# A change to a kernel

A Trainium2 kernel in raw Bass. Each change is traced through the code before it is run; then its result is given, and at the end why.

## The inputs

From the reference program:

~~~python
kernel_name = 'mk_sandwich_d2_jaxref_r8_e8e8c6'
~~~

The reference program's inputs, by name, type and shape:

~~~text
L0_attn_x: float32 [4, 512, 256]
L0_attn_W_in: float32 [1156, 256]
L0_attn_conv_w: float32 [640, 4]
L0_attn_conv_b: float32 [640]
L0_attn_A_log: float32 [4]
L0_attn_dt_bias: float32 [4]
L0_attn_D: float32 [4]
L0_attn_W_out: float32 [256, 512]
L0_ffn_W1: float32 [1024, 256]
L0_ffn_W2: float32 [256, 1024]
L0_ffn_W3: float32 [1024, 256]
L1_attn_memory: float32 [256, 128]
L1_attn_Wq: float32 [1024, 256]
L1_attn_Wk: float32 [1024, 128]
L1_attn_Wv: float32 [1024, 128]
L1_attn_Wo: float32 [256, 1024]
L1_attn_log_beta: float32 [8]
L1_attn_g_state: float32 [256]
L1_attn_b_state: float32 [256]
L1_attn_g_mem: float32 [128]
L1_attn_b_mem: float32 [128]
L1_ffn_ln1_w: float32 [256]
L1_ffn_ln2_w: float32 [256]
L1_ffn_kv_d_w: float32 [256, 64]
L1_ffn_q_d_w: float32 [256, 64]
L1_ffn_k_u_w: float32 [64, 128]
L1_ffn_v_u_w: float32 [64, 256]
L1_ffn_q_u_w: float32 [64, 128]
L1_ffn_rope_k_w: float32 [256, 128]
L1_ffn_rope_q_w: float32 [64, 128]
L1_ffn_o_w: float32 [256, 256]
L1_ffn_sh_gate: float32 [256, 128]
L1_ffn_sh_up: float32 [256, 128]
L1_ffn_sh_down: float32 [128, 256]
L1_ffn_r_gate: float32 [7, 256, 128]
L1_ffn_r_up: float32 [7, 256, 128]
L1_ffn_r_down: float32 [7, 128, 256]
L1_ffn_router_w: float32 [256, 7]
L1_ffn_router_b: float32 [7]
~~~

## The kernel

This version passes the check below. Parts that the changes do not touch are left out, as marked.

~~~python
from contextlib import ExitStack
import numpy as np
import concourse.bass as bass
from concourse import mybir
F32 = mybir.dt.float32
BF16 = mybir.dt.bfloat16
ALU = mybir.AluOpType
ACT = mybir.ActivationFunctionType
AX = mybir.AxisListType
P = 128
B, S, D = 4, 512, 256
TPB = S // P
TILES = B * TPB
# ... lines 14 to 24 left out
NHA, HDA, LAT = 16, 16, 64
NG = 4
NEXP, NR, INTER = 8, 7, 128
EPS = 1e-5
EPS_SSM = 1.1920929e-07
MASKED = -1e30
VEC = {}
_at = 0
for _name, _n in (("dt_bias", NH0), ("A_log", NH0), ("skip", NH0), ("conv_w", CJ * DCONV), ("conv_b", CJ),
                  ("log_beta", NHM), ("g_state", KD), ("b_state", KD), ("g_mem", 1), ("b_mem", 1),
                  ("ln1_w", KD), ("ln2_w", KD), ("router_b", NR)):
    VEC[_name] = (_at, _at + _n)
    _at += _n
NVEC = _at
def at(i, per, n):
    return i * per + n
def norm_stats(dve, src, stats, mv):
# ... lines 42 to 60 stand in the diff
            pool.memset(T["eps"][:], EPS)
            pool.memset(T["eps_ssm"][:], EPS_SSM)
def load_experts_block(nc, T, dram):
    with nc.Block() as block:
        @block.sync
# ... lines 66 to 72 stand in the diff
        def sb(name, shape, dt=F32):
            return ctx.enter_context(nc.sbuf_tensor(name, shape, dt))
        def sem(name):
            return ctx.enter_context(nc.semaphore(name))
        bank = [ctx.enter_context(nc.psum_tensor(f"m_bank{i}", [P, 512], F32)) for i in range(8)]
        stats = sb("m_stats", [P, TPB, 6])
        mv = sb("m_mv", [P, TPB, 2])
        var_eps = sb("m_var_eps", [P, TPB])
        rstd = sb("m_rstd", [P, TPB])
        xn = sb("m_xn", [P, TPB, D])
        xnT = sb("m_xnT", [P, KD, S])
        conv_in = sb("m_conv_in", [P, CJ, S + DCONV - 1])
        conv = sb("m_conv", [P, CJ, S])
        zs = sb("m_zs", [P, TPB, DI])
        neg_a = sb("m_neg_a", [P, NH0])
        dt_raw = sb("m_dt_raw", [P, TPB, NH0])
        nabs = sb("m_nabs", [P, TPB * NH0])
# ... lines 90 to 126 left out
        mv_ready, rstd_ready, xn_ready = sem("m_mv_ready"), sem("m_rstd_ready"), sem("m_xn_ready")
        xnT_in_psum, xnT_ready = sem("m_xnT_in_psum"), sem("m_xnT_ready")
        proj_done, conv_in_ready, conv_ready, silu_ready = (sem("m_" + n) for n in (
            "proj_done", "conv_in_ready", "conv_ready", "silu_ready"))
        dt_done, z_done, z_ready = sem("m_dt_done"), sem("m_z_done"), sem("m_z_ready")
        a_ready, nabs_ready, expn_ready, dA_ready = (sem("m_" + n) for n in (
            "a_ready", "nabs_ready", "expn_ready", "dA_ready"))
        xt_in_psum, xt_ready, bc_in_psum, cb_ready, cs_done, seg_ready, exp_ready = (sem("m_" + n) for n in (
            "xt_in_psum", "xt_ready", "bc_in_psum", "cb_ready", "cs_done", "seg_ready", "exp_ready"))
        xd_ready, xds_ready, W_ready, y_done, st_done, state_ready, yv_ready = (sem("m_" + n) for n in (
            "xd_ready", "xds_ready", "W_ready", "y_done", "st_done", "state_ready", "yv_ready"))
        ms_ready, rms_ready, yz_ready, yzT_in_psum, yzT_ready, o_done, omv_ready, ors_ready, x_ready = (
            sem("m_" + n) for n in ("ms_ready", "rms_ready", "yz_ready", "yzT_in_psum", "yzT_ready", "o_done",
                                    "omv_ready", "ors_ready", "x_ready"))
        block = ctx.enter_context(nc.Block())
        def tap(j, k):
            n = P if j < NH0 else DS
# ... lines 144 to 157 stand in the diff
                for t in range(TPB):
                    last = dve.bn_aggr(mv[:, t, :], stats[:, t, :])
                last.then_inc(mv_ready, 1)
            def normed_rows(b):
                dve.wait_ge(rstd_ready, at(b, 1, 1))
                for t in range(TPB):
                    last = dve.tensor_scalar(xn[:, t, :], X[:, b * TPB + t, :], mv[:, t, 0:1], rstd[:, t:t + 1],
                                             ALU.subtract, ALU.mult)
                last.then_inc(xn_ready, 1)
            def steps_and_conv(b):
                dve.memset(state[:], 0.0)
                dve.wait_ge(dt_done, at(b, 1, 1))
                dve.tensor_tensor(dt_raw[:], bank[0][:, 0:TPB * NH0].rearrange("p (t h) -> p t h", h=NH0),
                                  col("dt_bias").unsqueeze(1).to_broadcast([P, TPB, NH0]), ALU.add)
                dve.drain()
                raw = dt_raw[:].rearrange("p t h -> p (t h)")
                dve.scalar_tensor_tensor(nabs[:], raw, -1.0, raw, ALU.mult, ALU.min).then_inc(nabs_ready, 1)
# ... lines 175 to 193 left out
                dve.tensor_tensor(dA[:].rearrange("p (t h) -> p t h", h=NH0), dt[:],
                                  neg_a[:].unsqueeze(1).to_broadcast([P, TPB, NH0]), ALU.mult)
# ... lines 196 to 206 left out
            def chunks(b, more):
                def chunk_sums(t):
# ... lines 209 to 213 left out
                    dve.tensor_tensor(CBm[:], bank[3][:, P:2 * P], tri[:], ALU.mult).then_inc(cb_ready, 1)
                    dve.wait_ge(cs_done, c)
                    dve.tensor_tensor(diag[:], cs, ident[:].unsqueeze(1).to_broadcast([P, NH0, P]), ALU.mult)
                    dve.drain()
                    dve.tensor_reduce(cs_k[:], diag[:], AX.X, ALU.add)
# ... lines 219 to 246 left out
                def chunk_out(t):
# ... lines 248 to 250 left out
                    dve.tensor_tensor(X[:, b * TPB + t, :], X[:, b * TPB + t, :], onorm[:], ALU.add).then_inc(x_ready, 1)
# ... lines 252 to 254 left out
                for t in range(TPB):
                    chunk_state(t)
                    if t + 1 < TPB:
                        chunk_weights(t + 1)
                    if t + 2 < TPB:
                        chunk_sums(t + 2)
                    if t:
                        chunk_stats(t - 1)
                    if more and t == TPB - 1:
                        row_stats(b + 1)
                    chunk_gate(t)
                    if t:
                        chunk_out(t - 1)
                if more:
                    normed_rows(b + 1)
                chunk_stats(TPB - 1)
                chunk_out(TPB - 1)
                if more:
# ... lines 273 to 278 stand in the diff
            chunks(B - 1, False)
# ... lines 280 to 286 stand in the diff
                pool.drain()
                pool.tensor_tensor(rstd[:], var_eps[:], T["half_neg"][:, 0:TPB], ALU.pow).then_inc(rstd_ready, 1)
            def chunks(b, more):
                pool.wait_ge(dA_ready, at(b, 1, 1))
                four = lambda ap: ap.rearrange("p (h q) -> p h q", h=NH0)
                def chunk_inputs(t, between=None):
                    c = at(b, TPB, t + 1)
                    x4 = four(xt[:, t % 2, :])
                    pool.wait_ge(xt_ready, c)
                    if t >= 2:
                        pool.wait_ge(st_done, at(b, TPB, t - 1))
                        pool.wait_ge(yv_ready, at(b, TPB, t - 1))
                    pool.tensor_tensor(four(xd[:, t % 2, :]), x4, heads(dt[:, t, :]), ALU.mult).then_inc(xd_ready, 1)
                    pool.tensor_tensor(four(skip[:, t % 2, :]), x4, heads(skip_h), ALU.mult)
                    if between is not None:
                        out_rstd(between)
                    pool.wait_ge(exp_ready, c)
                    pool.tensor_tensor(dst[:], el[:], dt[:, t, :], ALU.mult)
# ... lines 305 to 309 left out
                    pool.wait_ge(omv_ready, at(b, TPB, t + 1))
                    pool.tensor_tensor(ove[:], omv[:, 1:2], T["eps"][:, 0:1], ALU.add)
                    pool.drain()
                    pool.tensor_tensor(ors[:], ove[:], T["half_neg"][:, 0:1], ALU.pow).then_inc(ors_ready, 1)
                chunk_inputs(0)
                chunk_inputs(1)
                for t in range(TPB):
                    pool.wait_ge(ms_ready, at(b, TPB, t + 1))
                    pool.tensor_tensor(ms_eps[:], ms[:], T["eps_ssm"][:, 0:1], ALU.add)
                    pool.drain()
                    pool.tensor_tensor(rms[:], ms_eps[:], T["half_neg"][:, 0:1], ALU.pow).then_inc(rms_ready, 1)
                    before = t - 1 if t else None
                    if t + 2 < TPB:
                        chunk_inputs(t + 2, before)
                    elif t:
                        out_rstd(before)
                if more:
# ... lines 327 to 333 stand in the diff
                o = to[:].rearrange("p (g two h) d -> p g two (h d)", two=2, h=span)
                pool.tensor_tensor(o[:, :, 0, :], a[:, :, 0, :], a[:, :, 1, :], ALU.add)
                pool.tensor_tensor(o[:, :, 1, :], a[:, :, 0, :], a[:, :, 1, :], ALU.subtract)
                pool.drain()
                src, to, span = to, src, 2 * span
            with pool.Fori(0, B - 1) as b:
                chunks(b, True)
# ... lines 341 to 347 stand in the diff
                for k in range(KD):
                    last = act.activation(xnT[:, k, :], bank[k][:], ACT.Copy)
                last.then_inc(xnT_ready, 1)
            def conv_and_gates(b):
                act.wait_ge(nabs_ready, at(b, 1, 1))
                act.activation(expn[:], nabs[:], ACT.Exp).then_inc(expn_ready, 1)
                for j in range(CJ):
                    n = P if j < NH0 else DS
                    act.wait_ge(proj_done, at(b, CJ, j + 1))
                    act.activation(conv_in[0:n, j, DCONV - 1:], bank[2 + j][0:n, :], ACT.Copy)
                    act.activation(conv[0:n, j, :], bank[2 + j][0:n, :], ACT.Identity, scale=tap(j, DCONV - 1),
                                   bias=vec[0:n, VEC["conv_b"][0] + j:VEC["conv_b"][0] + j + 1]).then_inc(conv_in_ready, 1)
                for t in range(TPB):
                    act.wait_ge(z_done, at(b, TPB, t + 1))
                    act.activation(zs[:, t, :], bank[1 + t][:], ACT.Silu).then_inc(z_ready, 1)
                for j in range(CJ):
                    n = P if j < NH0 else DS
# ... lines 365 to 388 left out
                chunk_inputs(0)
                chunk_inputs(1)
                for t in range(TPB):
                    act.wait_ge(yv_ready, at(b, TPB, t + 1))
                    act.activation(ysq[:], yv[:], ACT.Square, scale=float(DI) ** -0.5, accum_out=ms[:]).then_inc(ms_ready, 1)
                    if t:
                        chunk_columns(t - 1)
                    if t + 2 < TPB:
                        chunk_inputs(t + 2)
                chunk_columns(TPB - 1)
                if more:
                    columns(b + 1)
                    conv_and_gates(b + 1)
            columns(0)
            conv_and_gates(0)
            with act.Fori(0, B - 1) as b:
                chunks(b, True)
# ... lines 406 to 412 stand in the diff
                    for t in range(TPB):
                        last = pe.transpose(bank[k][:, t * P:(t + 1) * P], xn[:, t, k * P:(k + 1) * P], ident[:])
                last.then_inc(xnT_in_psum, 1)
            def projections(b, first):
                pe.wait_ge(xnT_ready, at(b, 1, 1))
                for t in range(TPB):
                    for k in range(KD):
                        last = pe.matmul(bank[0][:, t * NH0:(t + 1) * NH0], xnT[:, k, t * P:(t + 1) * P],
                                         w_in[:, k, WIN - NH0:WIN], start=k == 0, stop=k == KD - 1)
                last.then_inc(dt_done, 1)
                for j in range(CJ):
                    n = P if j < NH0 else DS
                    c0 = DI + j * P if j < NH0 else 2 * DI + (j - NH0) * DS
                    if not first and 2 + j in last_reader:
                        pe.wait_ge(last_reader[2 + j], at(b, TPB, 0))
                    for k in range(KD):
                        last = pe.matmul(bank[2 + j][0:n, :], w_in[:, k, c0:c0 + n], xnT[:, k, :], start=k == 0,
                                         stop=k == KD - 1)
                    last.then_inc(proj_done, 1)
                for t in range(TPB):
                    if t:
                        pe.wait_ge(conv_in_ready, at(b, CJ, t))
                    for k in range(KD):
                        last = pe.matmul(bank[1 + t][:], xnT[:, k, t * P:(t + 1) * P], w_in[:, k, 0:DI], start=k == 0,
                                         stop=k == KD - 1)
                    last.then_inc(z_done, 1)
            def chunks(b, more):
                def chunk_front(t):
                    cols = slice(t * P, (t + 1) * P)
# ... lines 442 to 446 left out
                    for h in range(NH0):
                        last = pe.transpose(bank[2][:, h * P:(h + 1) * P], conv[:, h, cols], ident[:])
                    last.then_inc(xt_in_psum, 1)
                    pe.transpose(bank[3][:, 0:DS], conv[0:DS, NH0, cols], ident[0:DS, 0:DS])
                    pe.matmul(bank[3][:, P:2 * P], conv[0:DS, NH0, cols], conv[0:DS, NH0 + 1, cols], start=True,
                              stop=True).then_inc(bc_in_psum, 1)
                    for h in range(NH0):
                        last = pe.matmul(bank[t % 2][:, h * P:(h + 1) * P], dA_rep[:, t * NH0 + h, :], tri[:],
# ... lines 455 to 469 left out
                def chunk_columns(t):
# ... lines 471 to 473 left out
                    for n in range(DI // P):
                        last = pe.transpose(bank[6][:, n * P:(n + 1) * P], yz[:, n * P:(n + 1) * P], ident[:])
                    last.then_inc(yzT_in_psum, 1)
                def chunk_out(t):
# ... lines 478 to 480 left out
                    for n in range(DI // P):
                        last = pe.matmul(bank[7][:, 0:D], yzT[:, n, :], w_out[:, n, :], start=n == 0,
# ... lines 483 to 485 left out
                pe.wait_ge(z_ready, at(b, TPB, TPB))
                pe.wait_ge(dA_ready, at(b, 1, 1))
                chunk_front(0)
                chunk_front(1)
                for t in range(TPB):
                    chunk_scan(t)
                    if t:
                        chunk_columns(t - 1)
                    if t + 2 < TPB:
                        chunk_front(t + 2)
                    if t:
                        chunk_out(t - 1)
                chunk_columns(TPB - 1)
                if more:
                    columns(b + 1)
                chunk_out(TPB - 1)
                if more:
# ... lines 503 to 508 stand in the diff
            chunks(B - 1, False)
def ffn_block(nc, T):
    X, ident, w1, w3, fly, had = (T[n] for n in ("X", "ident", "w1", "w3", "fly", "had"))
    with ExitStack() as ctx:
        def sb(name, shape, dt=F32):
            return ctx.enter_context(nc.sbuf_tensor(name, shape, dt))
        def sem(name):
            return ctx.enter_context(nc.semaphore(name))
        bank = [ctx.enter_context(nc.psum_tensor(f"f_bank{i}", [P, 512], F32)) for i in range(8)]
        stats = sb("f_stats", [P, TPB, 6])
        mv = sb("f_mv", [P, TPB, 2])
        var_eps = sb("f_var_eps", [P, TPB])
        rstd = sb("f_rstd", [P, TPB])
        xn = sb("f_xn", [P, TPB, D])
        xnT = sb("f_xnT", [P, KD, S])
        w2h = sb("f_w2h", [P, HT, D])
        act_gate = sb("f_act_gate", [P, 2, S])
# ... lines 526 to 532 left out
        mv_ready, rstd_ready, xn_ready = sem("f_mv_ready"), sem("f_rstd_ready"), sem("f_xn_ready")
# ... lines 534 to 538 left out
        block = ctx.enter_context(nc.Block())
        @block.gpsimd
        def _(pool):
            def row_rstd(g):
                pool.wait_ge(mv_ready, at(g, 1, 1))
                pool.tensor_tensor(var_eps[:], mv[:, :, 1], T["eps"][:, 0:TPB], ALU.add)
                pool.drain()
                pool.tensor_tensor(rstd[:], var_eps[:], T["half_neg"][:, 0:TPB], ALU.pow).then_inc(rstd_ready, 1)
            def group(g, final):
                if not final:
                    row_rstd(g + 1)
                for t in range(TPB):
                    pool.wait_ge(omv_ready, at(g, TPB, t + 1))
                    pool.tensor_tensor(ove[:, t:t + 1], omv[:, t, 1:2], T["eps"][:, 0:1], ALU.add)
                    pool.drain()
                    pool.tensor_tensor(ors[:, t:t + 1], ove[:, t:t + 1], T["half_neg"][:, 0:1],
                                       ALU.pow).then_inc(ors_ready, 1)
            row_rstd(0)
            with pool.Fori(0, B - 1) as g:
                group(g, False)
            group(B - 1, True)
        def normalise(dve, g):
            for t in range(TPB):
                dve.bn_stats(stats[:, t, :], X[:, g * TPB + t, :])
# ... lines 563 to 567 left out
            for t in range(TPB):
                last = dve.tensor_scalar(xn[:, t, :], X[:, g * TPB + t, :], mv[:, t, 0:1], rstd[:, t:t + 1],
                                         ALU.subtract, ALU.mult)
            last.then_inc(xn_ready, 1)
        @block.vector
        def _(dve):
            def group(g, final):
                for j in range(HT):
                    dve.wait_ge(up_done, at(g, HT, j + 1))
                    dve.wait_ge(gate_ready, at(g, HT, j + 1))
                    dve.tensor_tensor(hidden[:, j, :], bank[UP + j % 2][:], act_gate[:, j % 2, :],
                                      ALU.mult).then_inc(hidden_ready, 1)
                if not final:
                    normalise(dve, g + 1)
                for t in range(TPB):
                    dve.wait_ge(o_done, at(g, TPB, t + 1))
                    out = bank[OUT + t % 2][:, 0:D]
                    norm_stats(dve, out, ostats[:], omv[:, t, :]).then_inc(omv_ready, 1)
                    dve.wait_ge(ors_ready, at(g, TPB, t + 1))
                    dve.tensor_scalar(onorm[:, t % 2, :], out, omv[:, t, 0:1], ors[:, t:t + 1], ALU.subtract, ALU.mult)
                    dve.drain()
                    dve.tensor_tensor(X[:, g * TPB + t, :], X[:, g * TPB + t, :], onorm[:, t % 2, :],
                                      ALU.add).then_inc(x_ready, 1)
            normalise(dve, 0)
            with dve.Fori(0, B - 1) as g:
                group(g, False)
            group(B - 1, True)
        @block.scalar
        def _(act):
            def rows_out():
                for k in range(KD):
                    last = act.activation(xnT[:, k, :], bank[ROWS + k][:], ACT.Copy)
                last.then_inc(xnT_ready, 1)
            def group(g, final):
                for j in range(HT):
                    act.wait_ge(gate_done, at(g, HT, j + 1))
                    if j >= 2:
                        act.wait_ge(hidden_ready, at(g, HT, j - 1))
                    act.activation(act_gate[:, j % 2, :], bank[GATE + j % 2][:], ACT.Silu).then_inc(gate_ready, 1)
                if not final:
                    act.wait_ge(xnT_in_psum, at(g, 1, 2))
                    rows_out()
            for j in range(HT // 2):
                act.wait_ge(had_done, j + 1)
                act.activation(w2h[:, 2 * j:2 * j + 2, :], bank[j][:], ACT.Copy,
                               scale=float(HID) ** -0.5).then_inc(w2h_ready, 1)
            act.wait_ge(xnT_in_psum, 1)
            rows_out()
            with act.Fori(0, B - 1) as g:
                group(g, False)
            group(B - 1, True)
        @block.tensor
        def _(pe):
            def transposes(g):
                pe.wait_ge(xn_ready, at(g, 1, 1))
                for k in range(KD):
                    for t in range(TPB):
                        last = pe.transpose(bank[ROWS + k][:, t * P:(t + 1) * P], xn[:, t, k * P:(k + 1) * P], ident[:])
                last.then_inc(xnT_in_psum, 1)
            def group(g, final):
                pe.wait_ge(xnT_ready, at(g, 1, 1))
                for j in range(HT):
                    hs = slice(j * P, (j + 1) * P)
# ... lines 631 to 653 left out
            with pe.Fori(0, B - 1) as g:
                group(g, False)
            group(B - 1, True)
def memory_weights_block(nc, T):
    memory, wq, wk, wv, wo, ident, vec, G1, G2, G3 = (T[n] for n in (
        "memory", "wq", "wk", "wv", "wo", "ident", "vec", "G1", "G2", "G3"))
    col = lambda name: vec[:, VEC[name][0]:VEC[name][1]]
    with ExitStack() as ctx:
        def sb(name, shape, dt=F32):
            return ctx.enter_context(nc.sbuf_tensor(name, shape, dt))
        def sem(name):
            return ctx.enter_context(nc.semaphore(name))
# ... lines 666 to 680 left out
        block = ctx.enter_context(nc.Block())
        @block.vector
        def _(dve):
            dve.wait_ge(T["s_mem"], 16 * len(LOAD_MEM))
            for r in range(KN):
                dve.bn_stats(stats[:, r, :], memory[:, r, :])
            dve.drain()
            for r in range(KN):
                last = dve.bn_aggr(mv[:, r, :], stats[:, r, :])
            last.then_inc(mv_ready, 1)
            dve.wait_ge(rstd_ready, 1)
            for r in range(KN):
                last = dve.tensor_scalar(mn[:, r, :], memory[:, r, :], mv[:, r, 0:1], rstd[:, r:r + 1], ALU.subtract,
                                         ALU.mult)
            last.then_inc(mn_ready, 1)
            dve.wait_ge(beta_ready, 1)
            dve.tensor_scalar(beta[:], beta[:], 0.5, None, ALU.mult).then_inc(half_beta, 1)
            for j in range(NHM // 2):
                dve.wait_ge(kv_done, 2 * j + 2)
                dve.tensor_copy(VT[:, 2 * j:2 * j + 2, :], bank[2 * j + 1][:]).then_inc(vt_ready, 1)
            for n, (G, h) in enumerate(products):
                if n % 2:
                    dve.wait_ge(g_done, n + 1)
                    dve.tensor_copy(G[:, h, :, :], bank[n % 8][:]).then_inc(dve_out, 1)
        @block.gpsimd
        def _(pool):
            pool.wait_ge(mv_ready, 1)
            pool.tensor_tensor(var_eps[:], mv[:, :, 1], T["eps"][:, 0:KN], ALU.add)
            pool.drain()
            pool.tensor_tensor(rstd[:], var_eps[:], T["half_neg"][:, 0:KN], ALU.pow).then_inc(rstd_ready, 1)
            for t in range(TPB):
                pool.memset(T["V"][:, t, :, :], 0.0)
            for name in ("QP", "QA"):
                pool.memset(T[name][:], 0.0)
        @block.scalar
        def _(act):
            act.activation(beta[:], col("log_beta"), ACT.Exp).then_inc(beta_ready, 1)
            act.wait_ge(mnT_in_psum, 1)
            act.activation(mnT[:], bank[0][:, 0:NMEM], ACT.Identity, scale=col("g_mem"),
                           bias=col("b_mem")).then_inc(mnT_ready, 1)
            act.wait_ge(half_beta, 1)
            for j in range(NHM // 2):
                act.wait_ge(kv_done, 2 * j + 1)
                for i in range(2):
                    last = act.activation(KT[:, 2 * j + i, :], bank[2 * j][:, i * NMEM:(i + 1) * NMEM], ACT.Copy,
                                          scale=beta[:, 2 * j + i:2 * j + i + 1])
                last.then_inc(kt_ready, 1)
            for n, (G, h) in enumerate(products):
                if n % 2 == 0:
                    act.wait_ge(g_done, n + 1)
                    act.activation(G[:, h, :, :], bank[n % 8][:], ACT.Copy).then_inc(act_out, 1)
        @block.tensor
        def _(pe):
            pe.wait_ge(mn_ready, 1)
            for r in range(KN):
                last = pe.transpose(bank[0][:, r * P:(r + 1) * P], mn[:, r, :], ident[:])
            last.then_inc(mnT_in_psum, 1)
            pe.wait_ge(mnT_ready, 1)
            for j in range(NHM // 2):
                for w, b in ((wk, 2 * j), (wv, 2 * j + 1)):
                    for i in range(2):
                        h = 2 * j + i
                        last = pe.matmul(bank[b][:, i * NMEM:(i + 1) * NMEM], w[:, h * P:(h + 1) * P], mnT[:],
                                         start=True, stop=True)
                    last.then_inc(kv_done, 1)
            pe.wait_ge(kt_ready, NHM // 2)
            pe.wait_ge(vt_ready, NHM // 2)
            for n, (G, h) in enumerate(products):
                if n >= 8:
                    pe.wait_ge(dve_out if n % 2 else act_out, (n - 8) // 2 + 1)
                for piece in range(2):
                    lhs = (wq if G is G1 else VT)[:, h, piece * P:(piece + 1) * P]
                    rhs = wo[:, h, :] if G is G3 else KT[:, h, :]
                    last = pe.matmul(bank[n % 8][:, piece * NMEM:(piece + 1) * NMEM], lhs, rhs, start=True, stop=True)
                last.then_inc(g_done, 1)
# ... lines 756 to 780 left out
class Turn:
    def __init__(self, order, i, stages):
        self.order, self.i, self.stages = order, i, stages
    def events(self, kinds):
        for _, stage, kind, j, s, k in self.order:
            if kind in kinds:
                yield stage, kind, j, s, k
    def count(self, stage, kinds, key, of_kind):
        total = before = 0
        for _, st, *rest in self.order:
# ... lines 791 to 796 left out
def memory_block(nc, T):
    X, ident, vec, G1, G2, G3 = (T[n] for n in ("X", "ident", "vec", "G1", "G2", "G3"))
    col = lambda name, k: vec[:, VEC[name][0] + k:VEC[name][0] + k + 1]
    order = memory_schedule()
    with ExitStack() as ctx:
        def sb(name, shape, dt=F32):
            return ctx.enter_context(nc.sbuf_tensor(name, shape, dt))
        def sem(name):
            return ctx.enter_context(nc.semaphore(name))
# ... lines 806 to 835 left out
        block = ctx.enter_context(nc.Block())
# ... lines 837 to 840 left out
        def wait(eng, turn, stage, name, kind, j, s, k=0, back=0, head=None):
# ... lines 842 to 844 left out
            if isinstance(value, int) and value <= 0:
# ... lines 846 to 861 left out
        @block.vector
        def _(dve):
            def emit(turn, tile, stage, kind, j, s, k):
                hs = slice(HPS * j, HPS * (j + 1))
                if kind == "stats":
                    norm_stats(dve, X[:, tile, :], stats[:], mv[:]).then_inc(S_["stats"], 1)
                elif kind == "xn":
                    wait(dve, turn, stage, "rstd", "rstd", 0, 0)
                    dve.tensor_scalar(xn[:], X[:, tile, :], mv[:, 0:1], rstd[:, 0:1], ALU.subtract,
                                      ALU.mult).then_inc(S_["xn"], 1)
                elif kind == "max":
                    wait(dve, turn, stage, "scores", "scores", j, s)
                    dve.tensor_reduce(neg_max[:, hs], scores[:, hs, :], AX.X, ALU.max, negate=True).then_inc(S_["max"], 1)
# ... lines 875 to 891 left out
                elif kind == "out_norm":
# ... lines 893 to 895 left out
                    dve.tensor_tensor(X[:, tile, :], X[:, tile, :], onorm[:], ALU.add).then_inc(S_["out_norm"], 1)
            kinds = ("stats", "xn", "max", "square", "weights", "out_stats", "out_norm")
            turns(dve, kinds, emit, {n: n for n in kinds})
        @block.gpsimd
        def _(pool):
            pool.memset(one[:], 1.0)
            pool.memset(one_eps[:], 1.0 + EPS)
            pool.memset(eps_sq[:], EPS * EPS)
            pool.drain()
            def emit(turn, tile, stage, kind, j, s, k):
                hs = slice(HPS * j, HPS * (j + 1))
                if kind == "rstd":
                    wait(pool, turn, stage, "stats", "stats", 0, 0)
                    pool.tensor_tensor(var2[:], mv[:, 1:2], one_eps[:], ALU.mult)
                    pool.drain()
                    pool.tensor_tensor(var2[:], var2[:], eps_sq[:], ALU.add)
                    pool.drain()
                    pool.tensor_tensor(rstd[:], var2[:], T["half_neg"][:, 0:1], ALU.pow).then_inc(S_["rstd"], 1)
                elif kind == "start":
                    wait(pool, turn, stage, "max", "max", j, s)
                    pool.tensor_tensor(neg_tau[:, hs], neg_max[:, hs], one[:, hs], ALU.add).then_inc(S_["start"], 1)
                elif kind == "newton":
                    wait(pool, turn, stage, "square", "square", j, s, k)
                    pool.tensor_tensor(diff[:, hs], s2[:, hs], inv[:, hs], ALU.mult)
                    pool.drain()
                    pool.tensor_tensor(diff[:, hs], neg_tau[:, hs], diff[:, hs], ALU.subtract)
                    wait(pool, turn, stage, "root", "root", j, s, k)
                    pool.tensor_tensor(root[:, hs], root[:, hs], inv[:, hs], ALU.mult)
                    pool.drain()
                    pool.tensor_tensor(neg_tau[:, hs], diff[:, hs], root[:, hs], ALU.add).then_inc(S_["newton"], 1)
                elif kind == "out_rstd":
                    wait(pool, turn, stage, "out_stats", "out_stats", 0, 0)
                    pool.tensor_tensor(ove[:], omv[:, 1:2], T["eps"][:, 0:1], ALU.add)
                    pool.drain()
                    pool.tensor_tensor(ors[:], ove[:], T["half_neg"][:, 0:1], ALU.pow).then_inc(S_["out_rstd"], 1)
            kinds = ("rstd", "start", "newton", "out_rstd")
            turns(pool, kinds, emit, {n: n for n in kinds})
        @block.scalar
        def _(act):
            def emit(turn, tile, stage, kind, j, s, k):
                hs = slice(HPS * j, HPS * (j + 1))
                if kind == "xnT":
                    wait(act, turn, stage, "xn_transpose", "xn_transpose", 0, 0)
                    for n in range(KD):
                        last = act.activation(xnT[:, n, :], bank[:, ROWS, n * P:(n + 1) * P], ACT.Identity,
                                              scale=col("g_state", n), bias=col("b_state", n))
                    last.then_inc(S_["xnT"], 1)
                elif kind == "clip":
                    if k:
                        wait(act, turn, stage, "newton", "newton", j, s, k - 1)
                    else:
                        wait(act, turn, stage, "start", "start", j, s)
                    for n in range(HPS):
                        h = HPS * j + n
                        act.activation(u[:, h, :], scores[:, h, :], ACT.Relu,
                                       bias=neg_tau[:, h:h + 1], accum_out=s1[:, h:h + 1]).then_inc(S_["clip"], 1)
                elif kind == "root":
                    wait(act, turn, stage, "square", "square", j, s, k)
                    act.activation(root[:, hs], s2[:, hs], ACT.Sqrt).then_inc(S_["root"], 1)
                elif kind == "wT":
                    wait(act, turn, stage, "w_transpose", "w_transpose", j, s)
                    for n in range(HPS // 2):
                        h = HPS * j + 2 * n
                        last = act.activation(wT[:, h:h + 2, :, :], bank[:, t_bank(j) + n, :], ACT.Square)
                    last.then_inc(S_["wT"], 1)
            kinds = ("xnT", "clip", "root", "wT")
            turns(act, kinds, emit, {n: n for n in kinds})
        @block.tensor
        def _(pe):
            def emit(turn, tile, stage, kind, j, s, k):
                if kind == "xn_transpose":
                    wait(pe, turn, stage, "xn", "xn", 0, 0)
                    for n in range(KD):
                        last = pe.transpose(bank[:, ROWS, n * P:(n + 1) * P], xn[:, n * P:(n + 1) * P], ident[:])
# ... lines 970 to 982 left out
                elif kind == "w_transpose":
                    for n in range(HPS * KN):
# ... lines 985 to 987 left out
                        last = pe.transpose(bank[:, t_bank(j) + n // 4, n % 4 * P:(n % 4 + 1) * P], u[:, h, piece * P:(piece + 1) * P],
                                            ident[:])
# ... lines 990 to 1001 left out
def experts_block(nc, T, out):
    X, ident, vec = T["X"], T["ident"], T["vec"]
    kvq_d, k_pe, q_pe, q_rot, rk_pe, rk_rot = (T[n] for n in ("kvq_d", "k_pe", "q_pe", "q_rot", "rk_pe", "rk_rot"))
    cos_t, sin_t, v_u, o_w = (T[n] for n in ("cos_t", "sin_t", "v_u", "o_w"))
    router, before = T["router"], T["before"]
    gate, up, down = T["gate"], T["up"], T["down"]
    col = lambda name, k: vec[:, VEC[name][0] + k:VEC[name][0] + k + 1]
# ... lines 1009 to 1020 left out
    with ExitStack() as ctx:
        def sb(name, shape, dt=F32):
            return ctx.enter_context(nc.sbuf_tensor(name, shape, dt))
        def sem(name):
            return ctx.enter_context(nc.semaphore(name))
# ... lines 1026 to 1074 left out
        block = ctx.enter_context(nc.Block())
        def keys(kb):
            return (TPB - kb) * P
        def turns(eng, front, body):
            front(0)
            with eng.Fori(0, B - 1) as b:
                body(b, True)
            body(B - 1, False)
        @block.vector
        def _(dve):
# ... lines 1085 to 1088 left out
            dve.wait_ge(T["s_moe"], 16 * len(LOAD_MOE))
            dve.tensor_copy(ident_b[:], ident[:])
            dve.tensor_copy(mask_q[:], T["mask_q"][:])
            dve.tensor_copy(mask_k[:], T["mask_k"][:]).then_inc(R["setup"], 1)
            def row_stats(b):
                for t in range(TPB):
                    dve.bn_stats(stats[:, t, :], X[:, b * TPB + t, :])
# ... lines 1096 to 1099 left out
            def rms_rows(b):
                dve.wait_ge(R["rms"], at(b, 1, 1))
                for t in range(TPB):
                    last = dve.tensor_scalar(xr[:, t, :], X[:, b * TPB + t, :], mv[:, t, 0:1], rms[:, t:t + 1],
                                             ALU.subtract, ALU.mult)
                last.then_inc(R["xr"], 1)
            def normed_rows(b):
                for t in range(TPB):
                    dve.tensor_scalar(x0[:, t, :], X[:, b * TPB + t, :], mv[:, t, 0:1], rstd[:, t:t + 1], ALU.subtract,
# ... lines 1109 to 1121 left out
            def take_max(b, g, m):
                i, pair = PIECES[m]
                dve.wait_ge(R["piece"], at(b, NG * NP, g * NP + m + 1))
                dve.tensor_reduce(NM[:, i, 2 * pair:2 * pair + 2, HDA], banks[:, 2 * pair:2 * pair + 2, 0:(i + 1) * P],
                                  AX.X, ALU.max, negate=True).then_inc(R["max"], 1)
            def augment(b, g):
                dve.wait_ge(R["nm_done"], at(b, NG, g + 1))
                for j in range(4):
                    if g:
                        dve.wait_ge(R["fill"], at(b, NG * NF, (g - 1) * NF + LAST_FILL[j]))
                    hp = slice(SLOT * j, SLOT * (j + 1))
# ... lines 1133 to 1153 left out
            def route(b):
                dve.wait_ge(R["logits_done"], at(b, 1, 1))
                rb = vec[:, VEC["router_b"][0]:VEC["router_b"][1]]
# ... lines 1157 to 1173 left out
                dve.tensor_reduce(rank[:], above[:], AX.X, ALU.add)
# ... lines 1175 to 1177 left out
                dve.tensor_reduce(wsum[:], w[:], AX.X, ALU.add)
# ... lines 1179 to 1192 left out
            def body(b, more):
# ... lines 1194 to 1247 left out
                for t in range(TPB):
                    last = dve.tensor_tensor(X[:, b * TPB + t, :], X[:, b * TPB + t, :], h_rows[:, t, :], ALU.add)
                last.then_inc(R["x_out"], 1)
            turns(dve, front, body)
        @block.sync
        def _(sp):
            x_dram = out.rearrange("b (t p) d -> p b t d", p=P)
            for b in range(B):
                sp.wait_ge(R["x_out"], b + 1)
                sp.dma_start(x_dram[:, b], X[:, b * TPB:(b + 1) * TPB, :]).then_inc(T["s_out"], 16)
        @block.gpsimd
        def _(pool):
# ... lines 1260 to 1297 left out
        @block.scalar
        def _(act):
# ... lines 1300 to 1307 left out
            def values(b):
                if isinstance(b, int) and b == 0:
# ... lines 1310 to 1324 left out
            def pad_queries(b, g):
# ... lines 1326 to 1329 left out
                for j in range(4):
                    hp = slice(SLOT * j, SLOT * (j + 1))
                    last = act.activation(QP[hp, j, :], QT[hp, g, :], ACT.Copy)
                last.then_inc(R["qp"], 1)
            def weights(b, f):
# ... lines 1335 to 1337 left out
                width = sum(keys(kb) for _, kb, _ in FILLS[f % NF])
# ... lines 1339 to 1384 left out
        @block.tensor
        def _(pe):
            pe.wait_ge(T["s_moe"], 16 * len(LOAD_MOE))
            pe.wait_ge(T["s_exp"], 16 * len(LOAD_EXP))
            pe.wait_ge(R["setup"], 1)
            def to_columns():
                for k in range(KD):
                    for t in range(TPB):
                        last = pe.transpose(bank[2 + k][:, t * P:(t + 1) * P], xr[:, t, k * P:(k + 1) * P], ident[:])
# ... lines 1394 to 1411 left out
            def keys_or_queries(b, n):
                gs = slice(n // 2 * P, (n // 2 + 1) * P)
# ... lines 1414 to 1428 left out
            def piece(b, g, m):
# ... lines 1430 to 1434 left out
                queries = slice(i * P, (i + 1) * P)
# ... lines 1436 to 1441 left out
            def max_to_rows(b, g):
# ... lines 1443 to 1445 left out
                for i in range(TPB):
                    last = pe.transpose(bank[ROWS][:, i * P:(i + 1) * P], NM[:, i, :, :], ident[:])
# ... lines 1448 to 1471 left out
            def values_to_rows(b, g):
# ... lines 1473 to 1477 left out
                for i in range(TPB):
                    last = pe.transpose(bank[ROWS][:, i * P:(i + 1) * P], OT[:, i * P:(i + 1) * P], ident[:])
# ... lines 1480 to 1502 left out
            def body(b, more):
# ... lines 1504 to 1524 left out
                for n in range(2):
                    for t in (2 * n, 2 * n + 1):
                        for k in range(KD):
                            c0 = (t % 2 * KD + k) * P
                            last = pe.transpose(bank[n][:, c0:c0 + P], AO[:, t, k * P:(k + 1) * P], ident[:])
# ... lines 1530 to 1554 left out
                    pe.wait_ge(R["v"], at(b + 1, 2, 2))
                for e in range(NEXP):
                    if e >= 2:
                        pe.wait_ge(R["hidden"], at(b, NEXP, e - 1))
                    for k in range(KD):
                        last = pe.matmul(bank[e % 2], gate[:, e, k, :], hT[:, k, :], start=k == 0, stop=k == KD - 1)
                    last.then_inc(R["gate_done"], 1)
                    for k in range(KD):
                        last = pe.matmul(bank[2 + e % 2], up[:, e, k, :], hT[:, k, :], start=k == 0, stop=k == KD - 1)
                    last.then_inc(R["up_done"], 1)
                    if e == 0:
                        pe.wait_ge(R["logits"], at(b, 1, 1))
                    else:
                        expert_down(b, e - 1)
                    if more and e + 2 < 2 * NG:
                        keys_or_queries(b + 1, e + 2)
                expert_down(b, NEXP - 1)
                if more:
# ... lines 1573 to 1579 stand in the diff
            "router", "before", "mask_q", "mask_k")
LOAD_EXP = ("gate", "up", "down")
def program(nc, dram, shapes, out, upto=4):
    T = {}
    def place(ctx, names):
# ... lines 1585 to 1591 stand in the diff
            T[name] = keep.enter_context(nc.sbuf_tensor(name, [P, 2 * NHM], F32))
        place(keep, ("vec", "ident", "tri") + LOAD_MOE + LOAD_MEM)
# ... lines 1594 to 1602 stand in the diff
        for name, shape in (("V", [P, TPB, NHA, P]), ("QP", [P, 4, S]), ("QA", [P, 4, S])):
            T[name] = keep.enter_context(nc.sbuf_tensor(name, shape, F32))
        load_experts_block(nc, T, dram)
        if upto >= 3:
            with ExitStack() as memory:
                for name, pieces in (("G1", KD), ("G2", KN), ("G3", KN)):
                    T[name] = memory.enter_context(nc.sbuf_tensor(name, [P, NHM, pieces, NMEM], F32))
                memory_weights_block(nc, T)
                memory_block(nc, T)
        if upto >= 4:
            experts_block(nc, T, out)
        with nc.Block() as block:
            @block.sync
            def _(sp):
                if upto < 4:
                    for b in range(B):
                        sp.dma_start(out.rearrange("b (t p) d -> p b t d", p=P)[:, b],
                                     T["X"][:, b * TPB:(b + 1) * TPB, :]).then_inc(T["s_out"], 16)
                sp.wait_ge(T["s_out"], 16 * B)
                sp.wait_ge(T["s_mem"], 16 * len(LOAD_MEM))
                sp.wait_ge(T["s_moe"], 16 * len(LOAD_MOE))
                sp.wait_ge(T["s_exp"], 16 * len(LOAD_EXP))
def rows(a, parts=P):
    return np.ascontiguousarray(a.reshape(-1, parts, a.shape[-1]).transpose(1, 0, 2))
def shape_constants():
    f = np.float32
    ident = np.eye(P, dtype=f)
    tri = np.triu(np.ones((P, P), f))
    had = np.array([[1.0]], f)
    while had.shape[0] < P:
        had = np.block([[had, had], [had, -had]]).astype(f)
# ... lines 1634 to 1647 left out
    before = np.zeros((P, NR, NEXP), f)
# ... lines 1649 to 1651 left out
    return {"ident": ident, "tri": tri, "had": had, "cos_t": cos_t, "sin_t": sin_t,
            "before": before, "mask_q": mask_q, "mask_k": np.ascontiguousarray(mask_q.T)}
def lay_out(i):
# ... lines 1655 to 1658 left out
    vec = np.zeros((P, NVEC), np.float32)
    def put(name, a):
        vec[0:a.shape[0], VEC[name][0]:VEC[name][1]] = a
# ... lines 1662 to 1666 left out
    for j in range(CJ):
        c0, n = (j * P, P) if j < NH0 else (DI + (j - NH0) * DS, DS)
        vec[0:n, VEC["conv_w"][0] + j * DCONV:VEC["conv_w"][0] + (j + 1) * DCONV] = cw[c0:c0 + n]
        vec[0:n, VEC["conv_b"][0] + j] = cb[c0:c0 + n]
# ... lines 1671 to 1675 left out
    out["vec"] = vec
    out["w_in"] = rows(g("L0_attn_W_in").T)
    out["w_out"] = rows(g("L0_attn_W_out").T)
# ... lines 1679 to 1717 left out
def kernel(**inputs):
# ... lines 1719 to 1721 left out
    arrays, dram, shapes = {}, {}, {}
    for name, a in lay_out(inputs).items():
# ... lines 1724 to 1726 left out
        dram[name] = nc.dram_tensor(f"in_{name}", a.shape, mybir.dt.from_np(a.dtype), kind="ExternalInput").ap()
    out = nc.dram_tensor("out_x", (B, S, D), F32, kind="ExternalOutput").ap()
    program(nc, dram, shapes, out, UPTO)
    got = _run(nc, [arrays], core_ids=[0])
    return got.results[0]["out_x"]
~~~

## The check

Each version is built for the chip and then run in the instruction-level simulator with its race detector on. The run must end, and the outputs must be finite and agree with the reference within bounds. A version can fail by a data race, a semaphore race, a deadlock, NaN or inf, wrong values, a read of memory that it has not written, or a refusal by the build. The simulator fills memory that was never written with NaN and refuses most reads of bytes that still belong to an earlier tile. The race detector takes semaphore waits and drains, with what follows from them, as order. Queue order serves between TensorE's matmuls and transposes, except in the row-tile case below; on another engine it does not order a compute instruction's write after an earlier compute instruction's read, whatever the distance. It also counts as data races, when nothing orders them, two engines on one PSUM bank and 32-partition quadrant, reads included; two matmuls from different row tiles of one tiling mode into one bank and quadrant; and two Pool instructions in which different Q7 cores both read or both write the same 16 partitions, the cores being counted from each operand's start partition. A wait on an engine's compute instruction covers its earlier compute instructions. Most reads of SBUF or PSUM bytes last written under another tensor's name are refused, padding included.

## Change 1, to the kernel above

~~~diff
--- before.py
+++ after.py
@@ -42,19 +42,8 @@
     dve.bn_stats(stats, src)
     dve.drain()
     return dve.bn_aggr(mv, stats)
-def load_block(nc, T, dram):
+def load_block(nc, T):
     with nc.Block() as block:
-        @block.sync
-        def _(sp):
-            sp.dma_start(T["X"][:], dram["x"]).then_inc(T["s_x"], 16)
-            for name in LOAD_SSM:
-                sp.dma_start(T[name][:], dram[name]).then_inc(T["s_ssm"], 16)
-            for name in LOAD_FFN:
-                sp.dma_start(T[name][:], dram[name]).then_inc(T["s_ffn"], 16)
-            for name in LOAD_MEM:
-                sp.dma_start(T[name][:], dram[name]).then_inc(T["s_mem"], 16)
-            for name in LOAD_MOE:
-                sp.dma_start(T[name][:], dram[name]).then_inc(T["s_moe"], 16)
         @block.gpsimd
         def _(pool):
             pool.memset(T["half_neg"][:], -0.5)
@@ -66,7 +55,7 @@
         def _(sp):
             for name in LOAD_EXP:
                 sp.dma_start(T[name][:], dram[name]).then_inc(T["s_exp"], 16)
-def ssm_block(nc, T):
+def ssm_block(nc, T, dram):
     X, ident, tri, vec, w_in, w_out = (T[n] for n in ("X", "ident", "tri", "vec", "w_in", "w_out"))
     col = lambda name: vec[:, VEC[name][0]:VEC[name][1]]
     with ExitStack() as ctx:
@@ -144,14 +133,25 @@
             return vec[0:n, VEC["conv_w"][0] + j * DCONV + k:VEC["conv_w"][0] + j * DCONV + k + 1]
         def heads(ap):
             return ap.unsqueeze(2).to_broadcast([ap.shape[0], NH0, P])
+        @block.sync
+        def _(sp):
+            sp.dma_start(X[:, 0:TPB, :], dram["x"][:, 0:TPB, :]).then_inc(T["s_x"], 16)
+            for name in LOAD_SMALL:
+                sp.dma_start(T[name][:], dram[name]).then_inc(T["s_small"], 16)
+            for name in LOAD_SSM:
+                sp.dma_start(T[name][:], dram[name]).then_inc(T["s_ssm"], 16)
+            sp.dma_start(X[:, TPB:, :], dram["x"][:, TPB:, :]).then_inc(T["s_xs"], 16)
+            for name in LOAD_FFN:
+                sp.dma_start(T[name][:], dram[name]).then_inc(T["s_ffn"], 16)
+            for name in LOAD_MEM:
+                sp.dma_start(T[name][:], dram[name]).then_inc(T["s_mem"], 16)
+            for name in LOAD_MOE:
+                sp.dma_start(T[name][:], dram[name]).then_inc(T["s_moe"], 16)
         @block.vector
         def _(dve):
             dve.memset(conv_in[:, :, 0:DCONV - 1], 0.0)
-            dve.wait_ge(T["s_x"], 16)
-            dve.wait_ge(T["s_ssm"], 16 * len(LOAD_SSM))
-            dve.wait_ge(a_ready, 1)
-            dve.tensor_scalar(neg_a[:], neg_a[:], -1.0, None, ALU.mult)
             def row_stats(b):
+                dve.wait_ge(T["s_x"] if isinstance(b, int) and b == 0 else T["s_xs"], 16)
                 for t in range(TPB):
                     dve.bn_stats(stats[:, t, :], X[:, b * TPB + t, :])
                 dve.drain()
@@ -273,6 +273,9 @@
                     steps_and_conv(b + 1)
             row_stats(0)
             normed_rows(0)
+            dve.wait_ge(T["s_small"], 16 * len(LOAD_SMALL))
+            dve.wait_ge(a_ready, 1)
+            dve.tensor_scalar(neg_a[:], neg_a[:], -1.0, None, ALU.mult)
             steps_and_conv(0)
             with dve.Fori(0, B - 1) as b:
                 chunks(b, True)
@@ -280,7 +283,6 @@
         @block.gpsimd
         def _(pool):
             skip_h = col("skip")
-            pool.wait_ge(T["s_ssm"], 16 * len(LOAD_SSM))
             def row_rstd(b):
                 pool.wait_ge(mv_ready, at(b, 1, 1))
                 pool.tensor_tensor(var_eps[:], mv[:, :, 1], T["eps"][:, 0:TPB], ALU.add)
@@ -327,7 +329,9 @@
                     row_rstd(b + 1)
                 out_rstd(TPB - 1)
             row_rstd(0)
+            pool.wait_ge(T["s_small"], 16 * len(LOAD_SMALL))
             pool.wait_ge(T["s_ffn"], 16 * len(LOAD_FFN))
+            pool.wait_ge(xn_ready, 1)
             src, to, span = T["w2"], T["fly"], 1
             while span < HT:
                 a = src[:].rearrange("p (g two h) d -> p g two (h d)", two=2, h=span)
@@ -341,7 +345,7 @@
             chunks(B - 1, False)
         @block.scalar
         def _(act):
-            act.wait_ge(T["s_ssm"], 16 * len(LOAD_SSM))
+            act.wait_ge(T["s_small"], 16 * len(LOAD_SMALL))
             act.activation(neg_a[:], col("A_log"), ACT.Exp).then_inc(a_ready, 1)
             def columns(b):
                 act.wait_ge(xnT_in_psum, at(b, 1, 1))
@@ -406,7 +410,7 @@
             chunks(B - 1, False)
         @block.tensor
         def _(pe):
-            pe.wait_ge(T["s_ssm"], 16 * len(LOAD_SSM))
+            pe.wait_ge(T["s_small"], 16 * len(LOAD_SMALL))
             def columns(b):
                 pe.wait_ge(xn_ready, at(b, 1, 1))
                 for k in range(KD):
@@ -503,6 +507,7 @@
                     projections(b + 1, False)
             last_reader = {2: xt_ready, 3: cb_ready, 5: state_ready, 7: x_ready}
             columns(0)
+            pe.wait_ge(T["s_ssm"], 16 * len(LOAD_SSM))
             projections(0, True)
             with pe.Fori(0, B - 1) as b:
                 chunks(b, True)
@@ -1573,7 +1578,8 @@
                     first_max(b + 1)
                     pe.wait_ge(R["acc"], at(b, NEXP * 2, NEXP * 2))
             turns(pe, front, body)
-LOAD_SSM = ("vec", "ident", "tri", "w_in", "w_out")
+LOAD_SMALL = ("vec", "ident", "tri")
+LOAD_SSM = ("w_in", "w_out")
 LOAD_FFN = ("w1", "w3", "w2", "had")
 LOAD_MEM = ("memory", "wq", "wk", "wv", "wo")
 LOAD_MOE = ("kvq_d", "k_pe", "q_pe", "q_rot", "rk_pe", "rk_rot", "cos_t", "sin_t", "v_u", "o_w",
@@ -1585,7 +1591,7 @@
         for name in names:
             T[name] = ctx.enter_context(nc.sbuf_tensor(name, list(shapes[name]), F32))
     with ExitStack() as keep:
-        for name in ("s_x", "s_ssm", "s_ffn", "s_mem", "s_moe", "s_exp", "s_out"):
+        for name in ("s_x", "s_xs", "s_small", "s_ssm", "s_ffn", "s_mem", "s_moe", "s_exp", "s_out"):
             T[name] = keep.enter_context(nc.semaphore(name))
         T["X"] = keep.enter_context(nc.sbuf_tensor("X", [P, TILES, D], F32))
         for name in ("half_neg", "eps", "eps_ssm"):
@@ -1594,9 +1600,9 @@
         with ExitStack() as layer0:
             place(layer0, ("w_in", "w_out") + LOAD_FFN)
             T["fly"] = layer0.enter_context(nc.sbuf_tensor("fly", [P, HT, D], F32))
-            load_block(nc, T, dram)
+            load_block(nc, T)
             if upto >= 1:
-                ssm_block(nc, T)
+                ssm_block(nc, T, dram)
             if upto >= 2:
                 ffn_block(nc, T)
         place(keep, LOAD_EXP)
~~~

### Trace

1. The hunks, in order.
 - `load_block` loses its sync program and `dram`. The Pool memsets of `half_neg`, `eps`, `eps_ssm` stay.
 - `ssm_block` gains `dram` and a `@block.sync` program: X tiles 0 to TPB-1 on `s_x`, `LOAD_SMALL` on `s_small`, `LOAD_SSM` on `s_ssm`, X tiles TPB to 15 on `s_xs`, then FFN, MEM and MOE on their old semaphores.
 - Vector: the waits on `s_x`, `s_ssm`, `a_ready` and the negation of `neg_a` leave the head. `row_stats` gains an X wait. The negation follows `normed_rows(0)`, behind `s_small` and `a_ready`.
 - Pool: the `s_ssm` wait at the head goes; `s_small` and `xn_ready` waits are set around the `s_ffn` wait.
 - Scalar and TensorE heads wait `s_small`; TensorE waits `s_ssm` after `columns(0)`.
 - Name tuples are split, two semaphores are added, and the calls are changed.

2. Names and shapes. `LOAD_SMALL = ("vec", "ident", "tri")` is bound at module level before `program` runs. `ssm_block(nc, T, dram)` matches its new signature, and `s_xs` and `s_small` are in the semaphore tuple. `T["X"]` is `[P, TILES, D]` = [128, 16, 256]. The old whole copy used `dram["x"]` with the same extents. The slices are [128, 4, 256] and [128, 12, 256] on both sides, 4096 and 12288 bytes per partition, fp32 to fp32. Each is a plain load on the sync queue with partitions in dim 0, so it is legal there. Tiles 0 to 3 plus 4 to 15 cover all 16. No SBUF tensor is added.

3. Semaphore totals. `s_x` reaches 16 from one DMA, and `s_xs` reaches 16 from one. `s_small` has three DMAs, 48, and the waits are for 16*3 = 48. `s_ssm` has two, 32, and the wait is for 32. Could several DMAs on one semaphore meet a wait early? The Trainium skill (DMA: Bandwidth & Descriptors) says intermediate values do not tell which bytes have landed. Every wait here asks for the full total, so each needs all increments. `s_ffn`, `s_mem` and `s_moe` keep their totals and thresholds.

4. X on Vector. `row_stats(0)`: `b` is the int 0, so it waits `s_x` >= 16, then reads tiles 0..3. In the Fori over 0, 1, 2, `chunks(b, True)` calls `row_stats(b + 1)`; that index is a loop value, not an int, so the wait is `s_xs` >= 16. Trip 0 reads tiles 4..7, trip 1 reads 8..11 and trip 2 reads 12..15. The semaphore is never lowered in the printed code, so later trips pass at once. `chunks(B - 1, False)` calls no `row_stats`.
 Could the traced body freeze a choice for `b + 1 == 0`? The body is always for sample 1 or later, so `s_xs` is the right one on every trip.

5. Other X accesses while the second load is in flight. `chunk_out` at b=0 writes `X[:, b * TPB + t, :]`, tiles 0..3, while the load writes tiles 4..15. The bytes are disjoint. `normed_rows(0)` reads tiles 0..3 after the `s_x` wait. At b=1 `chunk_out` writes tiles 4..7, after `row_stats(1)` met `s_xs`. The printed Pool, Scalar and TensorE programs of this block name no X. `ffn_block` reads X on Vector, which already holds both waits. The output DMAs wait `R["x_out"]` from Vector, which brings both loads with it.

6. `neg_a`. Scalar: `act.wait_ge(T["s_small"], 48)`, then Exp of `col("A_log")` into `neg_a`, incrementing `a_ready`. `vec` is in LOAD_SMALL, so its bytes are present. Vector waits `a_ready` >= 1 and multiplies by -1 in place, once. The later reader is the dA product with `neg_a[:].unsqueeze(1)`. Is the write visible, given that the Trainium skill says Vector's flush does not make same-engine read-after-write safe? `steps_and_conv(0)` runs `dve.drain()` after `dt_raw` and before the dA product, so this is ordered.
 Does the move create a cycle? Scalar's Exp needs only the DMA. Vector's `normed_rows(0)` needs `rstd_ready` from Pool, whose `row_rstd(0)` needs `mv_ready` from Vector's `row_stats(0)`. That chain ends before the `a_ready` wait.

7. First Vector readers of constants. `row_stats` and `normed_rows` use X, stats, mv, rstd and xn, none from vec, ident or tri. `col("dt_bias")` is read in `steps_and_conv(0)`, after `s_small`. `tri` and `ident` are read in `chunk_sums`, later still. The printed Vector code does not read `w_in` or `w_out`, so dropping its `s_ssm` wait exposes nothing.

8. Pool. `row_rstd(0)` waits `mv_ready` and reads mv, `T["eps"]` and `T["half_neg"]`. The last two were memset by Pool in `load_block`, with that block's end between them and this read. Did the removed `s_ssm` wait order those memsets? It waited on sync's DMAs, not on a Pool instruction, so it never carried them; the block boundary does, and it remains. `skip_h` is only an access pattern; its data is read in `chunks`, after `s_small`.
 Then come `s_ffn` >= 64 and `xn_ready` >= 1, then the w2/fly passes. `xn_ready` becomes 1 at `normed_rows(0)`, which needs `rstd_ready` = 1 from the Pool instruction already issued. No cycle. Later increments come from Vector in order, so the first one is what meets threshold 1. The wait is stronger order, not weaker.

9. TensorE. `columns(0)` waits `xn_ready`, transposes xn against `ident`, and the head waited `s_small` >= 48. `w_in` is first read in `projections(0, True)`, directly behind `pe.wait_ge(T["s_ssm"], 32)`. `w_out` is read by TensorE in `chunk_out`, later on the same queue. PSUM banks and their waits are unchanged. The `s_ssm` wait depends on DMAs only, and sync has no waits in its program, so it cannot stall.

10. Scalar. Its operands from DRAM are vec slices: A_log, conv_w taps and conv_b, all under `s_small`. It names no w_in.

11. Lifetimes past the block. w_in and w_out live in `layer0`, and later `place(keep, LOAD_EXP)` may reuse the space. Could a late load overwrite the experts? TensorE waited the full `s_ssm` and Pool the full `s_ffn` inside the ssm block, so those loads are complete and covered before `layer0` closes. The MEM and MOE tensors are placed in `keep` before, so their loads may run past the block. Vector waits `s_mem` in the memory weights block, and TensorE reaches wk and wv through `mn_ready`. Experts waits `s_moe`. The FFN reader of `had`, w1 and w3 is in lines left out; Pool's `s_ffn` wait sits before the block's end exactly where the FFN block follows.

12. Weighing. Every moved read has a wait of full count before it: X by `s_x` or `s_xs`, the small constants by `s_small`, the weights by `s_ssm`. The riskiest access is Vector's read of tiles 4..15 while the second X load may still be running; `dve.wait_ge(... else T["s_xs"], 16)` inside `row_stats` closes it. The new Pool wait on `xn_ready` closes without a cycle. No fault is found, so the forecast is a pass; what risk is left lies in unprinted lines.

Verdict before the run: it passes the check (chance of passing: 93 in 100).

### Result

The version passed the check. It also gave the right result on a Trainium2 chip.

## Why change 1 passed

A near version failed with a semaphore race:

~~~text
SemaphoreRace: DVE (I-106) waits for semaphore $100 s_x >= 16, which can be met by SP (I-70) (incremented it to 16) and also by SP (I-78) (incremented it to 64): on hardware the wait may pass after either.
~~~

From that version to this one:

~~~diff
--- before.py
+++ after.py
@@ -136,14 +136,10 @@
         @block.sync
         def _(sp):
-            def rows_of(b):
-                ts = slice(b * TPB, (b + 1) * TPB)
-                sp.dma_start(X[:, ts, :], dram["x"][:, ts, :]).then_inc(T["s_x"], 16)
-            rows_of(0)
+            sp.dma_start(X[:, 0:TPB, :], dram["x"][:, 0:TPB, :]).then_inc(T["s_x"], 16)
             for name in LOAD_SMALL:
                 sp.dma_start(T[name][:], dram[name]).then_inc(T["s_small"], 16)
             for name in LOAD_SSM:
                 sp.dma_start(T[name][:], dram[name]).then_inc(T["s_ssm"], 16)
-            for b in range(1, B):
-                rows_of(b)
+            sp.dma_start(X[:, TPB:, :], dram["x"][:, TPB:, :]).then_inc(T["s_xs"], 16)
             for name in LOAD_FFN:
                 sp.dma_start(T[name][:], dram[name]).then_inc(T["s_ffn"], 16)
@@ -156,5 +152,5 @@
             dve.memset(conv_in[:, :, 0:DCONV - 1], 0.0)
             def row_stats(b):
-                dve.wait_ge(T["s_x"], 16 if isinstance(b, int) and b == 0 else 16 * B)
+                dve.wait_ge(T["s_x"] if isinstance(b, int) and b == 0 else T["s_xs"], 16)
                 for t in range(TPB):
                     dve.bn_stats(stats[:, t, :], X[:, b * TPB + t, :])
@@ -1596,5 +1592,5 @@
             T[name] = ctx.enter_context(nc.sbuf_tensor(name, list(shapes[name]), F32))
     with ExitStack() as keep:
-        for name in ("s_x", "s_small", "s_ssm", "s_ffn", "s_mem", "s_moe", "s_exp", "s_out"):
+        for name in ("s_x", "s_xs", "s_small", "s_ssm", "s_ffn", "s_mem", "s_moe", "s_exp", "s_out"):
             T[name] = keep.enter_context(nc.semaphore(name))
         T["X"] = keep.enter_context(nc.sbuf_tensor("X", [P, TILES, D], F32))
~~~

The easiest place to break was splitting the load of X so that Vector starts on tiles 0 to 3 while tiles 4 to 15 are in flight. This version gives each part its own semaphore: one DMA adds 16 to `s_x`, one adds 16 to `s_xs`, and `row_stats` waits on `T["s_x"] if isinstance(b, int) and b == 0 else T["s_xs"]` for 16. Each threshold is then the full total of one DMA.

The near version put four loads on `s_x`, total 64. Its first wait asked for 16, which nothing tied to `rows_of(0)`. The message names I-70 (to 16) and I-78 (to 64). In the order of the sync program, with one id per DMA, I-78 is likely `rows_of(3)`: 70 for `rows_of(0)`, 71 to 75 for the five constants and weights, 76 to 78 for `rows_of(1)` to `rows_of(3)`.

The deciding rule is in the message: a wait must not be able to pass on an increment that it did not count and that is ordered neither after the wait nor after the increments it counted. The Trainium skill (DMA: Bandwidth & Descriptors) gives the hardware ground. Completion is not in issue order, and two DMAs in flight on one semaphore can fill a count before the earlier one has landed.

`s_small`, `s_ssm` and `s_ffn` each carry several DMAs but are waited only at their full totals, 48, 32 and 64.

The trace in hindsight. Steps 3 and 4 decided it: `s_x` and `s_xs` get 16 from one DMA each, and the other split semaphores are waited at their full totals, 48 and 32. Step 12 named the read of tiles 4 to 15 behind `s_xs` as the riskiest, but the near version's message is about the other wait, the one for 16 ahead of tiles 0 to 3; its wait ahead of tiles 4 to 15 asked for the full 64. Step 3 asked the question that the message answers. The recount of 4096 and 12288 bytes, the thresholds and the Fori trips agrees with the code.

The result settles the unprinted `had`, w1 and w3 readers of step 11 for the check, and the unprinted Vector lines on which step 7 kept silent. The chip run gave the right values, which alone proves no ordering.

To carry over. When one load is split into several DMAs so that a consumer can start early, check that each wait asks for the full total of all DMAs on its semaphore, save those ordered after the wait or after the DMAs it counts; a part awaited alone while other parts are not so ordered needs its own semaphore, even when all are issued from one queue.
